# A change to a kernel

A Trainium2 kernel in raw Bass. Each change is traced through the code before it is run; then its result is given, and at the end why.

## The inputs

From the reference program:

~~~python
kernel_name = 'mk_xattn_ffn_d2_seqx_r8_88d656'
~~~

The reference program's inputs, by name, type and shape:

~~~text
x: float32 [8, 128, 128]
ctx_1024: float32 [8, 128, 128]
L0_xattn_Wq: float32 [128, 128]
L0_xattn_Wk: float32 [128, 128]
L0_xattn_Wv: float32 [128, 128]
L0_xattn_gate: float32 [1, 16, 1, 1]
L0_xattn_ln_g: float32 [128]
L0_xattn_ln_b: float32 [128]
L0_xattn_Wp: float32 [128, 128]
L0_xattn_bp: float32 [128]
L0_ffn_router_weight: float32 [16, 128]
L0_ffn_router_bias: float32 [16]
L0_ffn_gate_up_proj: float32 [16, 128, 256]
L0_ffn_gate_up_bias: float32 [16, 256]
L0_ffn_down_proj: float32 [16, 128, 128]
L0_ffn_down_bias: float32 [16, 128]
L1_xattn_Wq: float32 [128, 128]
L1_xattn_Wk: float32 [128, 128]
L1_xattn_Wv: float32 [128, 128]
L1_xattn_Wo: float32 [128, 128]
L1_ffn_gate_w: float32 [128, 8]
L1_ffn_base_wgu: float32 [128, 704]
L1_ffn_base_wd: float32 [352, 128]
L1_ffn_exp_wgu: float32 [8, 128, 704]
L1_ffn_exp_wd: float32 [8, 352, 128]
~~~

## The kernel

This version passes the check below. Parts that the changes do not touch are left out, as marked.

~~~python
from contextlib import ExitStack
import concourse.bass as bass
import numpy as np
from concourse import mybir
F32 = mybir.dt.float32
F32R = mybir.dt.float32r
BF16 = mybir.dt.bfloat16
ALU = mybir.AluOpType
ACT = mybir.ActivationFunctionType
AX_X = mybir.AxisListType.X
P = 128
B = 8
D = 128
H = 16
HD = D // H
GH = 4
G = H // GH
SLOT = P // GH
HB = 4
HALVES = B // HB
HT = HB * P
T = B * P
KEYS = 2 * P
LN_EPS = 1e-5
SCALE = float(HD) ** -0.5
E0, TOP0 = 16, 4
F0 = 128
ALPHA, LIMIT = 1.702, 7.0
E1, TOP1 = 8, 2
F1 = 352
CH1 = [(0, 128), (128, 128), (256, 96)]
# ... lines 32 to 39 stand in the diff
W_WIDTH = {"wv0": D, "wp0": D, "wv1": D, "rw0": E0, "gw1": E1}
W_AT, _at = {}, 0
for _n in W_NAMES:
    W_AT[_n] = _at
    _at += W_WIDTH[_n]
W_LN = _at
W_WO = _at + 2
W_END = W_WO + G * D
R_GATE, R_BP, R_RB, R_END = 0, H, H + D, H + D + E0
def two_layers(nc, x, ctx_t, qk_w, small_w, consts, rows, down_bias, gu_bias, part_sel, ident_bf, experts0, experts1, out):
    with ExitStack() as ctx:
        def sb(name, shape, dt=F32):
            return ctx.enter_context(nc.sbuf_tensor(name, shape, dt))
        def sem(name):
            return ctx.enter_context(nc.semaphore(name))
        ps = ctx.enter_context(nc.psum_tensor("ps", [P, 8, 512], F32))
        resid = sb("resid", [P, B, D])
        ctx_sb = sb("ctx_sb", [P, T])
        qk_hi = sb("qk_hi", [P, 4, G * P], F32R)
        qk_lo = sb("qk_lo", [P, 4, G * P], F32R)
        small = sb("small", [P, W_END])
        cst = sb("cst", [P, C_END])
        row = sb("row", [1, R_END])
# ... lines 63 to 69 stand in the diff
        idb = sb("idb", [P, P], BF16)
        xn = sb("xn", [P, B, D])
        stats = sb("stats", [P, B, 6])
        mv = sb("mv", [P, B, 3])
        rvar = sb("rvar", [P, B])
        rstd = sb("rstd", [P, B])
        x_f = sb("x_f", [P, T])
        x_hi = sb("x_hi", [P, T], F32R)
        x_lo = sb("x_lo", [P, T], F32R)
        c_f = sb("c_f", [P, HT])
        c_hi = sb("c_hi", [P, HT], F32R)
        c_lo = sb("c_lo", [P, HT], F32R)
        vals = sb("vals", [P, 2, HB, H, SLOT])
# ... lines 83 to 89 stand in the diff
        shift = sb("shift", [P, SH, GH, P], F32R)
        rsum = sb("rsum", [P, HB, H])
# ... lines 92 to 100 stand in the diff
        score = [sb(f"score{k}", [P, B, E0 + 8]) for k in range(2)]
        kept = sb("kept", [P, B, E0 + 8])
        tokw = sb("tokw", [P, B, E0])
        tokr = sb("tokr", [P, 2, B, E0])
        wparts = sb("wparts", [P, B, P], BF16)
        wt_bf = sb("wt_bf", [P, T], BF16)
        exp_f = sb("exp_f", [P, 2, 2 * F1])
        exp_d = sb("exp_d", [P, 2, 3 * D])
        exp_hi = sb("exp_hi", [P, 2, 2 * F1], F32R)
# ... lines 110 to 122 stand in the diff
        wt_f = room[:, 5, :]
        glu1 = room[:, 1:3, :].rearrange("p a (s n) -> p (a s) n", s=2)
        acc_sb = x_f
        ident = cst[:, C_ID:C_ID + P]
        qsel, ksel = cst[:, C_QSEL:C_QSEL + 1], cst[:, C_KSEL:C_KSEL + 1]
# ... lines 128 to 131 left out
        wo1 = small[:, W_WO:W_END].rearrange("p (g n) -> p g n", g=G)
        def sems(prefix, names):
            return {n: sem(prefix + n) for n in names.split()}
        loaded = sem("loaded")
        stored = sem("stored")
# ... lines 137 to 144 stand in the diff
            even, odd = stats[:, 0:n, 1:3], stats[:, 0:n, 4:6]
            for b in range(n):
                chain.step(dve.bn_stats(stats[:, b, :], src(b)))
            chain.sync()
            chain.step(dve.tensor_tensor(mv[:, 0:n, 0:2], even, odd, ALU.add))
            chain.step(dve.tensor_tensor(mv[:, 0:n, 2], even[:, :, 0], odd[:, :, 0], ALU.subtract))
            chain.sync()
            chain.step(dve.tensor_scalar(mv[:, 0:n, 1], mv[:, 0:n, 1], 1.0 / D, LN_EPS, ALU.mult, ALU.add))
            chain.step(dve.scalar_tensor_tensor(mv[:, 0:n, 2], mv[:, 0:n, 2], 0.25, mv[:, 0:n, 2], ALU.mult,
                                                ALU.mult))
            chain.step(dve.tensor_scalar(mv[:, 0:n, 0], mv[:, 0:n, 0], 0.5, None, ALU.mult))
            chain.sync()
            chain.step(dve.tensor_tensor(rvar[:, 0:n], mv[:, 0:n, 1], mv[:, 0:n, 2], ALU.add))
            chain.sync()
            dve.reciprocal(rvar[:, 0:n], rvar[:, 0:n]).then_inc(s[var], 1)
        class Chain:
            def __init__(self, eng, counter, base=0, per=None):
                self.eng, self.counter, self.base, self.per, self.n = eng, counter, base, per, 0
            def step(self, ins):
                self.n += 1
                ins.then_inc(self.counter, 1)
            def sync(self):
                self.eng.wait_ge(self.counter, self.base + self.n)
            def close(self):
                assert self.n == self.per, (self.n, self.per)
        block = ctx.enter_context(nc.Block())
# ... lines 171 to 176 stand in the diff
                sp.dma_start(exp_f[:, slot, 0:width], src[:, 0:width]).then_inc(ffn[k][f"wdma{slot}"], 16)
            if what != "gate_up":
                sp.dma_start(exp_d[:, slot, 0:d_width],
                             src[:, width:width + d_width]).then_inc(ffn[k][f"ddma{slot}"], 16)
        @block.sync
        def _(sp):
            for dst, src in ((resid[:], x.rearrange("b t d -> t b d")), (cst[:], consts), (qk_f, qk_w),
                             (ctx_sb[:], ctx_t), (small[:], small_w), (row[:], rows), (db0[:], down_bias), (biases[:], gu_bias),
                             (psel[:], part_sel), (idb[:], ident_bf)):
                sp.dma_start(dst, src).then_inc(loaded, 16)
            for e in range(2):
                fetch_expert(sp, 0, experts0[e], e)
            def block_queries(s, stk0, per_group):
                for g in range(G):
                    sp.wait_ge(s["stk"], stk0 + per_group * g + 1)
                    for j in range(GH):
                        rows_j = slice(SLOT * j, SLOT * (j + 1))
                        sp.dma_start(q_blk[rows_j, g, j, :].bitcast(F32),
                                     q_st[rows_j, g % 2, :].bitcast(F32)).then_inc(s[f"blk{g % 2}"], 16)
            def fetch_experts(k, experts, n):
                s = ffn[k]
                def gate_up(e, slot, src):
                    sp.wait_ge(s["wlo"], e - 1)
                    fetch_expert(sp, k, src, slot, "gate_up")
                def down(e, slot, src):
                    sp.wait_ge(s["wfree"], e - 1)
# ... lines 203 to 216 left out
            sp.wait_ge(ready["zeroed"], 1)
            with sp.Fori(0, HALVES) as i:
                block_queries(a0, i * (3 * G), 3)
# ... lines 220 to 227 stand in the diff
                    fetch_expert(sp, 1, experts1[e], e)
                fetch_experts(1, experts1, E1 + 1)
            last = [a0["res"], ffn[0]["res"], a1["res"], ffn[1]["res"]][STAGES - 1]
            per = [1, 1, 4, 1][STAGES - 1]
            for h in range(2):
                sp.wait_ge(last, per * (h + 1))
                sp.dma_start(out.rearrange("b t d -> t b d")[:, HB * h:HB * (h + 1), :],
                             resid[:, HB * h:HB * (h + 1), :]).then_inc(stored, 16)
            sp.wait_ge(stored, 32)
        LOADED = 16 * 10
        @block.gpsimd
        def _(pool):
# ... lines 240 to 243 left out
            pool.memset(vals[:], 0.0).then_inc(ready["ones"], 1)
            pool.wait_ge(ready["ones"], 2)
            pool.memset(vals[:, :, :, :, HD:HD + 1], 1.0).then_inc(ready["ones"], 1)
# ... lines 247 to 253 left out
            pool.memset(q_blk[:].bitcast(F32), 0.0).then_inc(ready["zeroed"], 1)
            pool.wait_ge(loaded, LOADED)
            with pool.Fori(0, HALVES) as i:
                for n in range(G * HB):
                    pool.wait_ge(a0["max"], i * 32 + 2 * n + 2)
                    if n >= SH:
                        pool.wait_ge(a0["st"], i * 32 + 2 * (n - SH + 1))
                    pool.tensor_tensor(shift[:, n % SH], ident.unsqueeze(1).to_broadcast([P, GH, P]),
                                       neg_max[:, n % SH, :].unsqueeze(2).to_broadcast([P, GH, P]),
                                       ALU.mult).then_inc(a0["shift"], 1)
            def low_parts(s, e, slot, width):
                pool.wait_ge(s["whi"], e + 1)
                pool.tensor_tensor(exp_lo[:, slot, 0:width], exp_f[:, slot, 0:width],
                                   exp_hi[:, slot, 0:width].bitcast(F32), ALU.subtract).then_inc(s["wlo"], 1)
            def weigh(s, n, e, h, unit, at):
                pool.wait_ge(s["glu"], n + 1)
                pool.wait_ge(s["wbc"], e * 2 + h + 1)
                pool.tensor_tensor(unit, unit, wbc[0:unit.shape[0], at, :], ALU.mult).then_inc(s["glw"], 1)
            if STAGES > 1:
# ... lines 273 to 280 left out
                with pool.Fori(0, E0 // 2 - 1) as i:
                    for slot in range(2):
                        expert0(i * 2 + slot, slot, False)
# ... lines 284 to 306 stand in the diff
                    low_parts(s, e, e, 2 * F1)
                def expert1(e, slot, last):
                    for h in range(2):
# ... lines 310 to 314 left out
                with pool.Fori(0, E1 // 2 - 1) as i:
# ... lines 316 to 320 left out
        def _(act):
            def copy(dst, src):
                return act.activation(dst, src, ACT.Copy)
            act.wait_ge(loaded, LOADED)
            act.activation(tanh_gate[:], row[:, R_GATE:R_GATE + H], ACT.Tanh).then_inc(ready["tanh"], 1)
            copy(negid[:], cst[:, C_NEG:C_NEG + P])
            copy(qk_hi[:], qk_f).then_inc(ready["qk_hi"], 1)
            def prelude(s, i, k):
                act.wait_ge(s["var"], i * k + 1)
                act.activation(rstd[:, 0:HB], rvar[:, 0:HB], ACT.Sqrt).then_inc(s["std"], 1)
                copy(c_f[:], ctx_sb[:, bass.ds(i * HT, HT)]).then_inc(s["ctxc"], 1)
                copy(c_hi[:], ctx_sb[:, bass.ds(i * HT, HT)]).then_inc(s["ctxc"], 1)
                act.wait_ge(s["xt"], i + 1)
                copy(x_f[:, 0:HT], ps[:, 0, :]).then_inc(s["xc"], 1)
                copy(x_hi[:, 0:HT], ps[:, 0, :]).then_inc(s["xc"], 1)
            def copy_values(s, base, c):
# ... lines 337 to 347 stand in the diff
                for c in range(2):
                    copy_values(s, i * 2, c)
                act.wait_ge(s["firstp"], i + 1)
                copy(first_b[:], ps[:, 3, :].rearrange("p (b d) -> p b d", b=HB)).then_inc(s["firstb"], 1)
                for n in range(3):
                    round_piece(s, i * 12, n)
                for n in range(G * HB):
                    g, b = divmod(n, HB)
                    for c in range(2):
                        act.wait_ge(s["st"], i * 32 + 2 * n + c + 1)
                        if n >= 2:
                            act.wait_ge(s["pv"], i * 16 + n - 1)
                        act.activation(probs[:, n % 2, c, :], ps[:, 4 + c, :], ACT.Exp,
                                       scale=SCALE).then_inc(s["exp"], 1)
                    for piece in pieces_at(n):
                        round_piece(s, i * 12, piece)
                    if g >= 1 and b == 1:
                        act.wait_ge(s["pv"], i * 16 + 4 * g)
                        copy(heads_t[:, g - 1, :], ps[:, 6 + (g - 1) % 2, :]).then_inc(s["ot"], 1)
                act.wait_ge(s["pv"], i * 16 + 16)
                copy(heads_t[:, G - 1, :], ps[:, 6 + (G - 1) % 2, :]).then_inc(s["ot"], 1)
                act.wait_ge(s["var2"], i + 1)
                act.activation(rstd[:, 0:HB], rvar[:, 0:HB], ACT.Sqrt).then_inc(s["std2"], 1)
                act.wait_ge(s["t2"], i + 1)
                act.activation(ln_t, ps[:, 6, :], ACT.Identity, bias=ln_b, scale=ln_g).then_inc(s["aff"], 1)
            def ffn_prelude(s, k):
                width = 2 * (F0, F1)[k]
                for e in range(2):
                    act.wait_ge(s[f"wdma{e}"], 16)
                    copy(exp_hi[:, e, 0:width], exp_f[:, e, 0:width]).then_inc(s["whi"], 1)
                act.wait_ge(s["var"], 1)
                act.activation(rstd[:], rvar[:], ACT.Sqrt).then_inc(s["std"], 1)
                act.wait_ge(s["xt"], 1)
                both = ps[:, 0:2, :].rearrange("p k n -> p (k n)")
                copy(x_f[:], both).then_inc(s["xc"], 1)
                copy(x_hi[:], both).then_inc(s["xc"], 1)
                act.wait_ge(s["lmax"], 1)
                e = (E0, E1)[k]
                act.activation(logit[:, :, 0:e], logit[:, :, 0:e], ACT.Exp).then_inc(s["e"], 1)
                act.wait_ge(s["wt"], 1)
                both = ps[:, 3:5, :].rearrange("p k n -> p (k n)")
                copy(wt_bf[:], both).then_inc(s["wtc"], 1)
                if k == 0:
                    copy(wt_f[:], both).then_inc(s["wtc"], 1)
            def high_parts(s, i, slot, k, units):
# ... lines 393 to 395 left out
                copy(exp_hi[:, slot, 0:width], exp_f[:, slot, 0:width]).then_inc(s["whi"], 1)
            def weights_copy(s, e, h, at):
                act.wait_ge(s["wb"], e * 2 + h + 1)
                copy(wbc[:, at, :], ps[:, 4 + h, :]).then_inc(s["wbc"], 1)
            def acc_copy(s):
                for h in range(2):
                    act.wait_ge(s["down"], h + 1)
                    copy(acc_sb[:, 512 * h:512 * (h + 1)], ps[:, 6 + h, :]).then_inc(s["acc"], 1)
            if STAGES > 1:
# ... lines 405 to 416 left out
                with act.Fori(0, E0 // 2 - 1) as i:
                    for slot in range(2):
                        expert0(i, slot, False)
                for slot in range(2):
                    expert0(E0 // 2 - 1, slot, True)
# ... lines 422 to 444 stand in the diff
                def silu(e, slot, h, c, m):
                    n = h * 3 + c
                    act.wait_ge(s["gu"], (e * 6 + n) * 2 + 1)
# ... lines 448 to 467 left out
        def _(dve):
            dve.wait_ge(loaded, LOADED)
            dve.wait_ge(ready["qk_hi"], 1)
            dve.tensor_tensor(qk_lo[:], qk_f, qk_hi[:].bitcast(F32), ALU.subtract).then_inc(ready["split"], 1)
            dve.tensor_scalar(up_b[:], biases[:, 1, :], 1.0, None, ALU.add)
            def normalised(s, chain, src, n, std, std_at, done):
                dve.wait_ge(s[std], std_at)
                for b in range(n):
                    dve.tensor_scalar(xn[:, b, :], src(b), mv[:, b, 0:1], rstd[:, b:b + 1], ALU.subtract,
                                      ALU.mult).then_inc(s[done], 1)
            def split_half(s, i):
                dve.wait_ge(s["ctxc"], i * 2 + 2)
                dve.tensor_tensor(c_lo[:], c_f[:], c_hi[:].bitcast(F32), ALU.subtract).then_inc(s["lo"], 1)
                dve.wait_ge(s["xc"], i * 2 + 2)
                dve.tensor_tensor(x_lo[:, 0:HT], x_f[:, 0:HT], x_hi[:, 0:HT].bitcast(F32),
                                  ALU.subtract).then_inc(s["lo"], 1)
            def stack_piece(s, base, per_group, n, blk, skip_first):
                g, kind = divmod(n, per_group)
                dve.wait_ge(s["rnd"], base + n + 1)
                src, hi = ps[:, n % 2, :], rnd[:, n % 2, :].bitcast(F32)
                if kind == 0:
                    if g >= 2:
                        dve.wait_ge(s[f"blk{g % 2}"], blk + 16 * GH * (g // 2))
                    dve.scalar_tensor_tensor(q_st[:, g % 2, :], hi, qsel, src, ALU.mult,
                                             ALU.add).then_inc(s["stk"], 1)
                else:
                    lead = 1 if skip_first and kind == 1 else 0
                    at = (kind - 1) * P
                    dve.scalar_tensor_tensor(
                        k_st[:, g, :, at + lead:at + P],
                        hi.rearrange("p (b k) -> p b k", b=HB)[:, :, lead:], ksel,
                        src.rearrange("p (b k) -> p b k", b=HB)[:, :, lead:], ALU.mult,
                        ALU.add).then_inc(s["stk"], 1)
            with dve.Fori(0, HALVES) as i:
                s = a0
                chain = Chain(dve, s["chain"], i * A0_CHAIN, A0_CHAIN)
                def tile_of_half(b):
                    return resid[:, bass.ds(i * HB + b, 1), :].rearrange("p o d -> p (o d)")
                layer_norm_stats(dve, s, tile_of_half, HB, chain, "var")
                normalised(s, chain, tile_of_half, HB, "std", i + 1, "norm")
# ... lines 508 to 542 left out
                half = resid[:, bass.ds(i * HB, HB), :]
# ... lines 544 to 547 left out
            def ffn_prelude(s, k):
# ... lines 549 to 554 left out
                dve.tensor_tensor(x_lo[:], x_f[:], x_hi[:].bitcast(F32), ALU.subtract).then_inc(s["lo"], 1)
# ... lines 556 to 589 left out
                for part in range(PARTS):
                    cols = wparts[:, :, E0 * part:E0 * part + e]
# ... lines 592 to 600 left out
            def ffn_residual(s):
                for h in range(2):
                    dve.wait_ge(s["tr"], h + 1)
                    half = resid[:, HB * h:HB * (h + 1), :]
                    dve.tensor_tensor(half, half, ps[:, h, :].rearrange("p (b d) -> p b d", b=HB),
                                      ALU.add).then_inc(s["res"], 1)
                dve.wait_ge(s["res"], 2)
            if STAGES > 1:
                s = ffn[0]
                ffn_prelude(s, 0)
                def clamp0(e, h, first=False):
                    at = bass.ds(e, 1)
# ... lines 613 to 620 left out
                def activate0(e, slot, h):
                    dve.wait_ge(s["glw"], e * 2 + h + 1)
                    dve.wait_ge(s["ua"], e * 2 + h + 1)
                    dve.scalar_tensor_tensor(act_f[:, 2 * slot + h, :], up_a[:, h, :], 1.0 - LIMIT,
                                             gate_a[:, h, :], ALU.max, ALU.mult).then_inc(s["act"], 1)
# ... lines 626 to 632 left out
                with dve.Fori(0, E0 // 2 - 1) as i:
                    for slot in range(2):
                        expert0(i * 2 + slot, slot, False)
                for slot in range(2):
# ... lines 637 to 673 stand in the diff
                def activate1(e, slot, h, c, m, routed):
                    n = h * 3 + c
                    at = (6 * slot + n) % 4
                    dve.wait_ge(s["gu"], (e * 6 + n) * 2 + 2)
                    dve.wait_ge(s["glw" if routed else "glu"], e * 6 + n + 1)
                    dve.tensor_tensor(act_f[0:m, at, :], glu1[0:m, at, :], ps[0:m, 2 + n % 2, :],
                                      ALU.mult).then_inc(s["act"], 1)
# ... lines 681 to 690 left out
        def _(pe):
            def mm(dst, lhs, rhs, start=True, stop=True):
                return pe.matmul(dst, lhs, rhs, start=start, stop=stop, skip_group_check=True)
            def three_pass(dst, lhs_hi, lhs_lo, rhs_hi, rhs_lo):
                mm(dst, lhs_hi, rhs_hi, True, False)
                mm(dst, lhs_hi, rhs_lo, False, False)
                return mm(dst, lhs_lo, rhs_hi, False, True)
# ... lines 698 to 700 left out
            def turn(s, count, base, src, n, bank, done):
                for b in range(n):
                    pe.wait_ge(s[count], base + b + 1)
                    ins = pe.transpose(ps[:, bank + b // 4, (b % 4) * P:(b % 4 + 1) * P], src[:, b, :], ident)
                ins.then_inc(s[done], 1)
            def values(s, wv, c, src):
                for b in range(HB):
                    ins = mm(ps[:, 1 + c, b * P:(b + 1) * P], src[:, b * P:(b + 1) * P], wv)
                ins.then_inc(s["v"], 1)
            def project_piece(s, layer, base, per_group, n):
                g, kind = divmod(n, per_group)
                if n >= 2:
                    pe.wait_ge(s["stk"], base + n - 1)
                which, hi, lo = (0, x_hi[:, 0:HT], x_lo[:, 0:HT]) if kind == 0 else \
                    (1, c_hi[:], c_lo[:]) if kind == 1 else (1, x_hi[:, 0:HT], x_lo[:, 0:HT])
                cols = slice(g * P, (g + 1) * P)
                three_pass(ps[:, n % 2, :], qk_hi[:, 2 * layer + which, cols], qk_lo[:, 2 * layer + which, cols],
                           hi, lo).then_inc(s["proj"], 1)
            with pe.Fori(0, HALVES) as i:
# ... lines 720 to 756 left out
                def weigh_values(n):
# ... lines 758 to 760 left out
                    for c in range(2):
                        pe.wait_ge(s["exp"], i * 32 + 2 * n + c + 1)
# ... lines 763 to 766 left out
                    ins.then_inc(s["pv"], 1)
# ... lines 768 to 779 left out
                pe.wait_ge(s["ot"], i * G + G)
# ... lines 781 to 792 left out
            def ffn_prelude(s, k):
                e = (E0, E1)[k]
                turn(s, "norm", 0, xn, B, 0, "xt")
                pe.wait_ge(s["xc"], 2)
                for t in range(B):
                    dst = ps[:, 2, t * e:(t + 1) * e]
                    ins = mm(dst, x_f[:, t * P:(t + 1) * P], w[("rw0", "gw1")[k]], True, k == 1)
                    if k == 0:
                        ins = mm(dst, one_row, row[:, R_RB:R_RB + e], False, True)
                ins.then_inc(s["logit"], 1)
                pe.wait_ge(s["wp"], 1)
                for t in range(B):
                    ins = mm(ps[:, 3 + t // 4, (t % 4) * P:(t % 4 + 1) * P], wparts[:, t, :], idb[:])
                ins.then_inc(s["wt"], 1)
                pe.wait_ge(s["wtc"], 2 - k)
                for h in range(2):
# ... lines 809 to 815 stand in the diff
                tokens = slice(h * 512, (h + 1) * 512)
                for at, b0, read in ((gate, 0, gate_read), (up, 2, up_read)):
                    if read is not None:
                        pe.wait_ge(*read)
                    cols = slice(at, at + m)
                    three_pass(ps[0:m, b0 + bank, :], hi[:, slot, cols], lo[:, slot, cols], x_hi[:, tokens],
                               x_lo[:, tokens]).then_inc(s["gu"], 1)
            def spread_weights(s, e, h):
                mm(ps[:, 4 + h, :], psel[:, bass.ds(e, 1), :].rearrange("p o m -> p (o m)"),
# ... lines 825 to 832 left out
            if STAGES > 1:
# ... lines 834 to 860 left out
                with pe.Fori(0, E0 // 2 - 1) as i:
                    for slot in range(2):
                        expert0(i, slot, False)
                for slot in range(2):
# ... lines 865 to 914 stand in the diff
                def gates1(e, slot, n, first=False):
                    h, c = divmod(n, 3)
                    at, m = CH1[c]
# ... lines 918 to 920 left out
                    gate_up(s, slot, at, F1 + at, m, h, n % 2, *reads)
                def down1(e, i, slot, n, final):
                    h, c = divmod(n, 3)
# ... lines 924 to 959 left out
def kernel(**inputs):
# ... lines 961 to 989 left out
    wo = np.zeros((GH, SLOT, G, D), f32)
# ... lines 991 to 1015 left out
~~~

## The check

Each version is built for the chip and then run in the instruction-level simulator with its race detector on. The run must end, and the outputs must be finite and agree with the reference within bounds. A version can fail by a data race, a semaphore race, a deadlock, NaN or inf, wrong values, a read of memory that it has not written, or a refusal by the build. The simulator fills memory that was never written with NaN and refuses most reads of bytes that still belong to an earlier tile.

## Change 1, to the kernel above

~~~diff
--- before.py
+++ after.py
@@ -32,8 +32,11 @@
 PARTS = 3
 OUTW = D + H
 SH = 3
+UQ = P // 2
+UNITS = B * P // UQ
+POOL_HEADS = 4
 STAGES = 4
-A0_CHAIN, A1_CHAIN = 24, 10
+A0_CHAIN = 24
 C_ID, C_NEG, C_QSEL, C_KSEL, C_ONE, C_GATHER = 0, 128, 256, 257, 258, 258 + P
 C_END = C_GATHER + G * OUTW
 W_NAMES = ["wv0", "wp0", "wv1", "rw0", "gw1"]
@@ -63,7 +66,7 @@
         negid = sb("negid", [P, P], F32R)
         ones = sb("ones", [P, P], F32R)
         ones_but0 = sb("ones_but0", [P, P], F32R)
-        zero_r = sb("zero_r", [P, 512], F32R)
+        zero_r = sb("zero_r", [P, P], F32R)
         tanh_gate = sb("tanh_gate", [1, H])
         db0 = sb("db0", [P, D])
         psel = sb("psel", [P, E0, P], BF16)
@@ -83,7 +86,7 @@
         first_v = sb("first_v", [1, HB, H, HD])
         first_b = sb("first_b", [P, HB, D])
         rnd = sb("rnd", [P, 2, 512], F32R)
-        q_st = sb("q_st", [P, 2, HT], F32R)
+        q_st = sb("q_st", [P, G, HT], F32R)
         q_blk = sb("q_blk", [P, G, GH, HT], F32R)
         k_st = sb("k_st", [P, G, HB, KEYS], F32R)
         neg_max = sb("neg_max", [P, SH, GH])
@@ -92,9 +95,9 @@
         attn = sb("attn", [P, HB, H, HD])
         attn_bf = sb("attn_bf", [P, HB, D], BF16)
         ln_t = attn[:].rearrange("p b h d -> p (b h d)")
-        hmax = sb("hmax", [P, 2, P], F32R)
-        hrec = sb("hrec", [P, 2, P])
-        heads1 = sb("heads1", [P, 2, G, P])
+        hmax = sb("hmax", [P, 2, UQ], F32R)
+        hrec = sb("hrec", [P, 2, UQ])
+        heads1 = sb("heads1", [P, G, P])
         logit = sb("logit", [P, B, E0])
         top8 = sb("top8", [P, B, 8])
         rmax = sb("rmax", [P, B])
@@ -110,13 +113,14 @@
         exp_lo = sb("exp_lo", [P, 2, 2 * F1], F32R)
         biases = sb("biases", [P, 2, E0])
         up_b = sb("up_b", [P, E0])
+        k1 = k_st[:].rearrange("p g b k -> p g (b k)")
         room = sb("room", [P, 6, 1024])
         flat = room[:].rearrange("p a n -> p (a n)")
         qk_f = flat[:, 0:2048].rearrange("p (w n) -> p w n", w=4)
         probs = flat[:, 0:2048].rearrange("p (s c n) -> p s c n", s=2, c=2)
         heads_t = flat[:, 2048:4096].rearrange("p (g n) -> p g n", g=G)
-        hprobs = flat[:, 0:4096].rearrange("p (s h q) -> p s h q", s=2, h=H)
-        hsum = flat[:, 4096:6144].rearrange("p (s h q) -> p s h q", s=2, h=H // 2)
+        hprobs = flat[:, 0:3072].rearrange("p (s h q) -> p s h q", s=3, h=H)
+        hsum = flat[:, 3072:4096].rearrange("p (s h q) -> p s h q", s=2, h=H // 2)
         gate_a, up_a = (room[:, n, :].rearrange("p (s n) -> p s n", s=2) for n in (2, 5))
         wbc = room[:, 0:2, :].rearrange("p a (s n) -> p (a s) n", s=2)
         act_f = room[:, 3:5, :].rearrange("p a (s n) -> p (a s) n", s=2)
@@ -137,8 +141,8 @@
         ready = sems("ready_", "zeroed ones tanh split qk_hi")
         a0 = sems("a0_", "var std norm xt ctxc xc lo v vcopy first firstp firstb proj rnd stk blk0 blk1 qk max shift st "
                          "exp pv ot gat attn var2 std2 norm2 t2 aff wp res chain")
-        a1 = sems("a1_", "var std norm xt ctxc xc lo v vcopy proj rnd stk blk0 blk1 st max nm exp sum rec wts pv ot wo "
-                         "res chain pchain")
+        a1 = sems("a1_", "var std norm xt xc xlo ctxc clo v vcopy proj rnd stk blk0 blk1 blk2 blk3 st max nm exp pairs sum "
+                         "rec wtd wtp pv ot wo res chain")
         ffn = [sems(f"f{k}_", "var std norm xt xc lo logit lmax e tokw wp wt wtc wdma0 wdma1 ddma0 ddma1 wfree whi wlo gu wb wbc "
                               "ga ua glu glw act down acc tr res chain") for k in range(2)]
         def layer_norm_stats(dve, s, src, n, chain, var):
@@ -171,6 +175,7 @@
         def pieces_at(n):
             g, b = divmod(n, HB)
             return [] if g + 1 == G or b > 1 else [3 * (g + 1) + 2] if b else [3 * (g + 1), 3 * (g + 1) + 1]
+        PIECES1 = [(what, half, g) for what, half in (("k", 1), ("q", 0), ("k", 0), ("q", 1)) for g in range(G)]
         def fetch_expert(sp, k, src, slot, what="both"):
             width, d_width = ((2 * F0, D), (2 * F1, 3 * D))[k]
             if what != "down":
@@ -220,8 +225,15 @@
             if STAGES > 1:
                 fetch_experts(0, experts0, E0)
             if STAGES > 2:
-                with sp.Fori(0, HALVES) as i:
-                    block_queries(a1, i * (2 * G), 2)
+                for b in range(B):
+                    sp.wait_ge(a1["stk"], (2 if b < HB else 4) * G)
+                    if b >= HB:
+                        sp.wait_ge(a1["st"], 2 * (b - HB) + 2)
+                    cols = slice((b % HB) * P, (b % HB + 1) * P)
+                    for j in range(GH):
+                        rows_j = slice(SLOT * j, SLOT * (j + 1))
+                        sp.dma_start(q_blk[rows_j, :, j, cols].bitcast(F32),
+                                     q_st[rows_j, :, cols].bitcast(F32)).then_inc(a1[f"blk{b % HB}"], 16)
             if STAGES > 3:
                 for e in range(2):
                     sp.wait_ge(ffn[0]["down"], 2)
@@ -284,23 +296,21 @@
                 for slot in range(2):
                     expert0(E0 - 2 + slot, slot, True)
             if STAGES > 2:
-                with pool.Fori(0, HALVES) as i:
-                    chain = Chain(pool, a1["pchain"], i * (3 * HB), 3 * HB)
-                    for b in range(HB):
-                        pool.wait_ge(a1["exp"], i * HB + b + 1)
-                        if b >= 2:
-                            pool.wait_ge(a1["rec"], i * HB + b - 1)
-                        chain.step(pool.tensor_tensor(hsum[:, b % 2], hprobs[:, b % 2, 0:8, :],
-                                                      hprobs[:, b % 2, 8:16, :], ALU.add))
-                        for k in (4, 2, 1):
-                            chain.sync()
-                            ins = pool.tensor_tensor(hsum[:, b % 2, 0:k, :], hsum[:, b % 2, 0:k, :],
-                                                     hsum[:, b % 2, k:2 * k, :], ALU.add)
-                            if k > 1:
-                                chain.step(ins)
-                            else:
-                                ins.then_inc(a1["sum"], 1)
-                    chain.close()
+                s = a1
+                def pair_sums(u):
+                    pool.wait_ge(s["exp"], u + 1)
+                    if u >= 2:
+                        pool.wait_ge(s["sum"], u - 1)
+                    pool.tensor_tensor(hsum[:, u % 2], hprobs[:, u % 3, 0:H // 2, :], hprobs[:, u % 3, H // 2:H, :],
+                                       ALU.add).then_inc(s["pairs"], 1)
+                pair_sums(0)
+                for u in range(UNITS):
+                    if u + 1 < UNITS:
+                        pair_sums(u + 1)
+                    pool.wait_ge(s["rec"], u + 1)
+                    mine = hprobs[:, u % 3, H - POOL_HEADS:H, :]
+                    pool.tensor_tensor(mine, mine, hrec[:, u % 2, :].unsqueeze(1).to_broadcast([P, POOL_HEADS, UQ]),
+                                       ALU.mult).then_inc(s["wtp"], 1)
             if STAGES > 3:
                 s = ffn[1]
                 for e in range(2):
@@ -337,11 +347,11 @@
                 act.wait_ge(s["v"], base + c + 1)
                 copy(vals[:, c, :, :, 0:HD], ps[:, 1 + c, :].rearrange("p (b h d) -> p b h d", b=HB, h=H)
                      ).then_inc(s["vcopy"], 1)
-            def round_piece(s, base, n):
+            def round_piece(s, base, n, bank=0):
                 act.wait_ge(s["proj"], base + n + 1)
                 if n >= 2:
                     act.wait_ge(s["stk"], base + n - 1)
-                copy(rnd[:, n % 2, :], ps[:, n % 2, :]).then_inc(s["rnd"], 1)
+                copy(rnd[:, n % 2, :], ps[:, bank + n % 2, :]).then_inc(s["rnd"], 1)
             with act.Fori(0, HALVES) as i:
                 s = a0
                 prelude(s, i, 1)
@@ -422,23 +432,42 @@
                 acc_copy(s)
             if STAGES > 2:
                 s = a1
-                with act.Fori(0, HALVES) as i:
-                    prelude(s, i, 1)
-                    copy_values(s, i, 0)
-                    for n in range(2 * G):
-                        round_piece(s, i * (2 * G), n)
-                    for b in range(HB):
-                        act.wait_ge(s["nm"], i * HB + b + 1)
-                        act.activation(hprobs[:, b % 2].rearrange("p h q -> p (h q)"),
-                                       ps[:, 4 * (b % 2):4 * (b % 2) + 4, :].rearrange("p k n -> p (k n)"),
-                                       ACT.Exp, scale=SCALE).then_inc(s["exp"], 1)
-                        if b >= 1:
-                            act.wait_ge(s["pv"], i * HB + b)
-                            copy(heads1[:, (b - 1) % 2].rearrange("p g q -> p (g q)"),
-                                 ps[:, 4 * ((b - 1) % 2), :]).then_inc(s["ot"], 1)
-                    act.wait_ge(s["pv"], i * HB + HB)
-                    copy(heads1[:, (HB - 1) % 2].rearrange("p g q -> p (g q)"),
-                         ps[:, 4 * ((HB - 1) % 2), :]).then_inc(s["ot"], 1)
+                def exponentials(u):
+                    act.wait_ge(s["nm"], u + 1)
+                    if u >= 3:
+                        act.wait_ge(s["pv"], u - 2)
+                    act.activation(hprobs[:, u % 3].rearrange("p h q -> p (h q)"),
+                                   ps[:, 2 * (u % 3):2 * (u % 3) + 2, :].rearrange("p k n -> p (k n)"),
+                                   ACT.Exp, scale=SCALE).then_inc(s["exp"], 1)
+                def weighted_values(b):
+                    act.wait_ge(s["pv"], 2 * b + 2)
+                    if b:
+                        act.wait_ge(s["wo"], b)
+                    copy(heads1[:].rearrange("p g q -> p (g q)"), ps[:, 7, :]).then_inc(s["ot"], 1)
+                for half in range(HALVES):
+                    act.wait_ge(s["v"], half + 1)
+                    copy(vals[:, half, :, :, 0:HD], ps[:, half, :].rearrange("p (b h d) -> p b h d", b=HB, h=H)
+                         ).then_inc(s["vcopy"], 1)
+                act.wait_ge(s["var"], 1)
+                act.activation(rstd[:], rvar[:], ACT.Sqrt).then_inc(s["std"], 1)
+                for n in range(G):
+                    round_piece(s, 0, n, 6)
+                act.wait_ge(s["proj"], G)
+                copy(c_hi[:], ctx_sb[:, 0:HT]).then_inc(s["ctxc"], 1)
+                act.wait_ge(s["xt"], 1)
+                for half in range(HALVES):
+                    copy(x_hi[:, half * HT:(half + 1) * HT], ps[:, 2 + half, :]).then_inc(s["xc"], 1)
+                for n in range(G, 3 * G + 2):
+                    round_piece(s, 0, n, 6)
+                exponentials(0)
+                for n in range(3 * G + 2, 4 * G):
+                    round_piece(s, 0, n, 6)
+                for u in range(UNITS):
+                    if u + 1 < UNITS:
+                        exponentials(u + 1)
+                    if u >= 2 and u % 2 == 0:
+                        weighted_values(u // 2 - 1)
+                weighted_values(B - 1)
             if STAGES > 3:
                 s = ffn[1]
                 ffn_prelude(s, 1)
@@ -637,37 +666,62 @@
                     expert0(E0 - 2 + slot, slot, slot == 1)
                 ffn_residual(s)
             if STAGES > 2:
-                with dve.Fori(0, HALVES) as i:
-                    s = a1
-                    chain = Chain(dve, s["chain"], i * A1_CHAIN, A1_CHAIN)
-                    def tile_of_half(b):
-                        return resid[:, bass.ds(i * HB + b, 1), :].rearrange("p o d -> p (o d)")
-                    layer_norm_stats(dve, s, tile_of_half, HB, chain, "var")
-                    normalised(s, chain, tile_of_half, HB, "std", i + 1, "norm")
-                    split_half(s, i)
-                    for n in range(2 * G):
-                        stack_piece(s, i * (2 * G), 2, n, i * 128, False)
-                    by_head = ps[:].rearrange("p k (j q) -> p q (k j)", j=GH)
-                    def head_max(b):
-                        dve.wait_ge(s["st"], i * HB + b + 1)
-                        dve.tensor_reduce(hmax[:, b % 2, :], by_head[:, :, H * (b % 2):H * (b % 2) + H], AX_X,
-                                          ALU.max).then_inc(s["max"], 1)
-                    head_max(0)
-                    head_max(1)
-                    for b in range(HB):
-                        dve.wait_ge(s["sum"], i * HB + b + 1)
-                        dve.reciprocal(hrec[:, b % 2, :], hsum[:, b % 2, 0, :]).then_inc(s["rec"], 1)
-                        dve.wait_ge(s["rec"], i * HB + b + 1)
-                        dve.tensor_tensor(hprobs[:, b % 2], hprobs[:, b % 2],
-                                          hrec[:, b % 2, :].unsqueeze(1).to_broadcast([P, H, P]),
-                                          ALU.mult).then_inc(s["wts"], 1)
-                        dve.wait_ge(s["wo"], i * HB + b + 1)
-                        tile = tile_of_half(b)
-                        dve.tensor_tensor(tile, tile, ps[:, 4 * (b % 2) + 1, 0:D], ALU.add).then_inc(s["res"], 1)
-                        if b + 2 < HB:
-                            head_max(b + 2)
-                    dve.wait_ge(s["res"], i * HB + HB)
-                    chain.close()
+                s = a1
+                chain = Chain(dve, s["chain"])
+                def stack1(n):
+                    what, half, g = PIECES1[n]
+                    dve.wait_ge(s["rnd"], n + 1)
+                    if what == "q" and half == 1 and g == 0:
+                        for b in range(HB):
+                            dve.wait_ge(s[f"blk{b}"], 16 * GH)
+                    dst, sel = (q_st[:, g, :], qsel) if what == "q" else (k1[:, g, half * HT:(half + 1) * HT], ksel)
+                    dve.scalar_tensor_tensor(dst, rnd[:, n % 2, :].bitcast(F32), sel, ps[:, 6 + n % 2, :], ALU.mult,
+                                             ALU.add).then_inc(s["stk"], 1)
+                def head_max(u):
+                    dve.wait_ge(s["st"], u + 1)
+                    if u >= 2:
+                        dve.wait_ge(s["nm"], u - 1)
+                    scores = ps[:, 2 * (u % 3):2 * (u % 3) + 2, :].rearrange("p k (a q) -> p q (k a)", q=UQ)
+                    dve.tensor_reduce(hmax[:, u % 2, :], scores, AX_X, ALU.max).then_inc(s["max"], 1)
+                def add_batch(b):
+                    dve.wait_ge(s["wo"], b + 1)
+                    dve.tensor_tensor(resid[:, b, :], resid[:, b, :], ps[:, 6, 0:D], ALU.add).then_inc(s["res"], 1)
+                layer_norm_stats(dve, s, lambda b: resid[:, b, :], B, chain, "var")
+                for n in range(2):
+                    stack1(n)
+                normalised(s, chain, lambda b: resid[:, b, :], B, "std", 1, "norm")
+                for n in range(2, G):
+                    stack1(n)
+                dve.wait_ge(s["ctxc"], 1)
+                dve.tensor_tensor(c_lo[:], ctx_sb[:, 0:HT], c_hi[:].bitcast(F32), ALU.subtract).then_inc(s["clo"], 1)
+                for half in range(HALVES):
+                    dve.wait_ge(s["xc"], half + 1)
+                    cols = slice(half * HT, (half + 1) * HT)
+                    dve.tensor_tensor(x_lo[:, cols], ps[:, 2 + half, :], x_hi[:, cols].bitcast(F32),
+                                      ALU.subtract).then_inc(s["xlo"], 1)
+                for n in range(G, 3 * G):
+                    stack1(n)
+                head_max(0)
+                stack1(3 * G)
+                head_max(1)
+                for n in range(3 * G + 1, 4 * G):
+                    stack1(n)
+                for u in range(UNITS):
+                    if u + 2 < UNITS:
+                        head_max(u + 2)
+                    dve.wait_ge(s["sum"], u + 1)
+                    if u >= 2:
+                        dve.wait_ge(s["wtp"], u - 1)
+                    dve.reciprocal(hrec[:, u % 2, :], ps[:, 2 * (u % 3), 0:UQ]).then_inc(s["rec"], 1)
+                    dve.wait_ge(s["rec"], u + 1)
+                    mine = hprobs[:, u % 3, 0:H - POOL_HEADS, :]
+                    dve.tensor_tensor(mine, mine,
+                                      hrec[:, u % 2, :].unsqueeze(1).to_broadcast([P, H - POOL_HEADS, UQ]),
+                                      ALU.mult).then_inc(s["wtd"], 1)
+                    if u >= 3 and u % 2 == 1:
+                        add_batch((u - 3) // 2)
+                add_batch(B - 1)
+                dve.wait_ge(s["res"], B)
             if STAGES > 3:
                 s = ffn[1]
                 ffn_prelude(s, 1)
@@ -809,7 +863,7 @@
                     if k == 0:
                         mm(ps[:, 6 + h, :], db0[:], wt_f[:, h * 512:(h + 1) * 512], True, False)
                     else:
-                        mm(ps[:, 6 + h, :], zero_r[:, 0:P], zero_r[:], True, False)
+                        mm(ps[:, 6 + h, :], zero_r[:], x_hi[:, 0:512], True, False)
                 pe.wait_ge(s["lo"], 1)
             def gate_up(s, slot, gate, up, m, h, bank, gate_read=None, up_read=None):
                 hi, lo = exp_hi, exp_lo
@@ -865,50 +919,100 @@
                     expert0(E0 // 2 - 1, slot, slot == 1)
                 ffn_end(s)
             if STAGES > 2:
-                with pe.Fori(0, HALVES) as i:
-                    s = a1
-                    turn(s, "norm", i * HB, xn, HB, 0, "xt")
-                    pe.wait_ge(s["ctxc"], i * 2 + 2)
-                    values(s, w["wv1"], 0, c_f)
-                    pe.wait_ge(s["vcopy"], i + 1)
-                    pe.wait_ge(s["lo"], i * 2 + 2)
-                    for n in range(2 * G):
-                        project_piece(s, 1, i * (2 * G), 2, n)
-                    def head_scores(b):
-                        if b >= 2:
-                            pe.wait_ge(s["res"], i * HB + b - 1)
-                        for g in range(G):
-                            if b == 0:
-                                pe.wait_ge(s[f"blk{g % 2}"], i * 128 + 64 * (g // 2 + 1))
-                            ins = mm(ps[:, 4 * (b % 2) + g, :].rearrange("p (j q) -> p j q", j=GH),
-                                     k_st[:, g, b, 0:P], q_blk[:, g, :, b * P:(b + 1) * P], True, False)
-                        ins.then_inc(s["st"], 1)
-                    def less_max(b):
-                        pe.wait_ge(s["max"], i * HB + b + 1)
-                        for g in range(G):
-                            ins = mm(ps[:, 4 * (b % 2) + g, :].rearrange("p (j q) -> p j q", j=GH), negid[:],
-                                     hmax[:, b % 2, :].unsqueeze(1).to_broadcast([P, GH, P]), False, True)
-                        ins.then_inc(s["nm"], 1)
-                    pe.wait_ge(s["stk"], i * (2 * G) + 2 * G)
-                    head_scores(0)
-                    head_scores(1)
-                    less_max(0)
-                    less_max(1)
+                s = a1
+                def project1(n):
+                    what, half, g = PIECES1[n]
+                    if n >= 2:
+                        pe.wait_ge(s["stk"], n - 1)
+                    if what == "k":
+                        which, hi, lo = 3, c_hi[:], c_lo[:]
+                        if half == 0 and g == 0:
+                            pe.wait_ge(s["clo"], 1)
+                    else:
+                        cols = slice(half * HT, (half + 1) * HT)
+                        which, hi, lo = 2, x_hi[:, cols], x_lo[:, cols]
+                        if g == 0:
+                            pe.wait_ge(s["xlo"], half + 1)
+                    cols = slice(g * P, (g + 1) * P)
+                    three_pass(ps[:, 6 + n % 2, :], qk_hi[:, which, cols], qk_lo[:, which, cols],
+                               hi, lo).then_inc(s["proj"], 1)
+                def head_scores(u):
+                    b, r = divmod(u, 2)
+                    if u == 0:
+                        pe.wait_ge(s["stk"], 3 * G)
+                        pe.wait_ge(s["xlo"], 2)
+                    if r == 0:
+                        pe.wait_ge(s[f"blk{b % HB}"], 16 * GH * (b // HB + 1))
+                    if u >= 3:
+                        pe.wait_ge(s["rec"], u - 2)
+                    at = (b % HB) * P + r * UQ
+                    for g in range(G):
+                        ins = mm(ps[:, 2 * (u % 3) + g // 2, (g % 2) * GH * UQ:(g % 2 + 1) * GH * UQ
+                                    ].rearrange("p (j q) -> p j q", j=GH),
+                                 k1[:, g, b * P:(b + 1) * P], q_blk[:, g, :, at:at + UQ], g % 2 == 0, False)
+                    ins.then_inc(s["st"], 1)
+                def less_max(u):
+                    pe.wait_ge(s["max"], u + 1)
+                    for k in range(2):
+                        ins = mm(ps[:, 2 * (u % 3) + k, :].rearrange("p (a q) -> p a q", q=UQ), negid[:],
+                                 hmax[:, u % 2, :].unsqueeze(1).to_broadcast([P, H // 2, UQ]), False, True)
+                    ins.then_inc(s["nm"], 1)
+                def head_sum(u):
+                    pe.wait_ge(s["pairs"], u + 1)
+                    for h in range(H // 2):
+                        ins = mm(ps[:, 2 * (u % 3), 0:UQ], ident, hsum[:, u % 2, h, :], h == 0, h == H // 2 - 1)
+                    ins.then_inc(s["sum"], 1)
+                def weigh_values1(u):
+                    b, r = divmod(u, 2)
+                    if u == 0:
+                        pe.wait_ge(s["stk"], 4 * G)
+                        pe.wait_ge(s["vcopy"], 2)
+                    elif r == 0:
+                        pe.wait_ge(s["ot"], b)
+                    pe.wait_ge(s["wtd"], u + 1)
+                    pe.wait_ge(s["wtp"], u + 1)
+                    for g in range(G):
+                        for j in range(GH):
+                            ins = mm(ps[SLOT * j:SLOT * (j + 1), 7, g * P + r * UQ:g * P + (r + 1) * UQ],
+                                     vals[:, b // HB, b % HB, GH * g + j, :], hprobs[:, u % 3, GH * g + j, :])
+                    ins.then_inc(s["pv"], 1)
+                def project_out(b):
+                    pe.wait_ge(s["ot"], b + 1)
+                    if b:
+                        pe.wait_ge(s["res"], b)
+                    for g in range(G):
+                        ins = mm(ps[:, 6, 0:D], heads1[:, g, :], wo1[:, g, :], g == 0, g == G - 1)
+                    ins.then_inc(s["wo"], 1)
+                for half in range(HALVES):
                     for b in range(HB):
-                        pe.wait_ge(s["wts"], i * HB + b + 1)
-                        for g in range(G):
-                            for j in range(GH):
-                                ins = mm(ps[SLOT * j:SLOT * (j + 1), 4 * (b % 2), g * P:(g + 1) * P],
-                                         vals[:, 0, b, GH * g + j, :], hprobs[:, b % 2, GH * g + j, :])
-                        ins.then_inc(s["pv"], 1)
-                        pe.wait_ge(s["ot"], i * HB + b + 1)
-                        for g in range(G):
-                            ins = mm(ps[:, 4 * (b % 2) + 1, 0:D], heads1[:, b % 2, g, :], wo1[:, g, :],
-                                     g == 0, g == G - 1)
-                        ins.then_inc(s["wo"], 1)
-                        if b + 2 < HB:
-                            head_scores(b + 2)
-                            less_max(b + 2)
+                        at = (half * HB + b) * P
+                        ins = mm(ps[:, half, b * P:(b + 1) * P], ctx_sb[:, at:at + P], w["wv1"])
+                    ins.then_inc(s["v"], 1)
+                for n in range(G):
+                    project1(n)
+                turn(s, "norm", 0, xn, B, 2, "xt")
+                for n in range(G, 3 * G):
+                    project1(n)
+                pe.wait_ge(s["vcopy"], 2)
+                head_scores(0)
+                head_scores(1)
+                for n in (12, 13):
+                    project1(n)
+                less_max(0)
+                for n in (14, 15):
+                    project1(n)
+                for u in range(UNITS):
+                    if u + 2 < UNITS:
+                        head_scores(u + 2)
+                    if u + 1 < UNITS:
+                        less_max(u + 1)
+                    if u >= 3 and u % 2 == 1:
+                        project_out((u - 3) // 2)
+                    head_sum(u)
+                    if u >= 1:
+                        weigh_values1(u - 1)
+                weigh_values1(UNITS - 1)
+                project_out(B - 1)
             if STAGES > 3:
                 s = ffn[1]
                 ffn_prelude(s, 1)
~~~

### Trace

1. Hunks in diff order.
   - Constants: `UQ`=64, `UNITS`=16, `POOL_HEADS`=4; `A1_CHAIN` goes.
   - `zero_r` shrinks to [P,P]; `q_st` grows to G slots; `hmax`, `hrec` and `heads1` shrink.
   - `k1` views `k_st`; `hprobs` becomes three slots and `hsum` two, in `room`.
   - a1 semaphores: `xlo`, `clo`, `blk2`, `blk3`, `pairs`, `wtd`, `wtp` are new; `lo`, `wts`, `pchain` go.
   - `PIECES1`: k half 1, q half 0, k half 0, q half 1.
   - SP copies query blocks per batch.
   - Pool: pair sums, and 4 of 16 head multiplies.
   - ACT: `bank` argument, value copies, 16 pieces, exponentials, `heads1`.
   - DVE: the whole batch's norm, stacking, maxima, reciprocals, residual.
   - PE: `ffn_prelude` zeroing with `x_hi`; a1 is unrolled, with values in banks 0,1, turn in 2,3, pieces in 6,7, scores in 0..5, `pv` in 7 and `wo` in 6.

2. Space. `q_st` adds 2*512*4 = 4096 bytes per partition. `zero_r` frees 384*4 = 1536, `hmax` and `hrec` 512 each, `heads1` 2048. The net is -512 bytes. `hprobs` needs 3*16*64 = 3072 words and `hsum` 2*8*64 = 1024; both match their slices.

3. Can `zero_r[:]` by `x_hi[:, 0:512]` give anything but zero? Both are F32R, `x_hi` is written under `xc` and PE has done `pe.wait_ge(s["xc"], 2)`, so finite times zero is zero. The memset of `zero_r` is in left-out lines.

4. Pieces. Piece 0 is k half 1 and reads `c_hi`/`c_lo` without a new load. After a0's second trip these hold context half i=1 (`copy(c_hi[:], ctx_sb[:, bass.ds(i * HT, HT)])`), and no printed ffn line writes them, so the operand is right. `c_hi` is replaced after `act.wait_ge(s["proj"], G)`, once pieces 0..3 have read it. `c_lo` follows `ctxc`, and piece 8 waits `clo`. Piece n reuses bank 6+n%2 after `stk` >= n-1, so piece n-2 has been read by DVE, which itself follows ACT through `rnd`. The two readers of one bank are therefore ordered.

5. Query blocks. SP's b=0..3 wait `stk` 8 (k half 1 and q half 0); b=4..7 wait 16 and `st` 2(b-4)+2, the last score reading those columns. Piece 12 overwrites `q_st` only after blk0..3 each reach 64, four copies of 16. Counts from b=4..7 cannot fill that early, since they need `stk` 16. Off-diagonal zeros in `q_blk` are untouched.

6. Start-up order. PE: pieces 0..3, turn, 4..11, scores 0 and 1, 12, 13, `less_max(0)`, 14, 15. DVE: `head_max(0)`, piece 12, `head_max(1)`, then 13..15. Piece 14 needs `stk` 13, meaning stack 12, which precedes `head_max(1)` on DVE. ACT does pieces up to 13, then `exponentials(0)` on `nm` 1, which PE issues after piece 13. No cycle appears.

7. Steady loop, u=3. PE: `head_scores(5)` writes banks 4,5 after `rec` >= 3, so unit 2's sum has been read. `less_max(4)` waits max 5, issued by DVE at u=2. `project_out(0)` waits `ot` 1, issued by ACT at u=2 after `pv` 2, which PE raised at u=2. `head_sum(3)` waits `pairs` 4, which implies the exponential has read the bank. `weigh_values1(2)` waits `wtd`/`wtp` 3. At the end, u=15 runs `project_out(6)` and `weigh_values1(14)`; then unit 15, `ot` 8, `res` 7 and `project_out(7)` follow. The counts close.

8. Buffer reuse. `hprobs` slot u%3 waits `pv` u-2 (unit u-3). `hsum` slot waits `sum` u-1 (unit u-2). `hmax` waits `nm` u-1. `hrec` waits `wtp` u-1 for Pool; DVE's own earlier read is covered because `sum` u+1 comes after PE waited `wtd` u-1. Pool's heads 12..15 and DVE's 0..11 are disjoint, and both follow the pair sum through `rec`.

9. Accumulation flags. `head_scores` starts on g%2==0: the first clears the bank, the second writes the other 256 columns with clear bits and overwrites. `less_max` then adds over 512 columns. The PSUM page of the Trainium skill allows this because the columns are disjoint. Operand legality: Pool touches only SBUF, and the new DVE two-tensor reads have one PSUM input each.

10. The stage boundary. The removed PE block opened with `turn(s, "norm", i * HB, xn, HB, 0, "xt")`, so PE could not touch bank 0 until DVE had raised a1's `norm`. DVE raises `norm` after `ffn_residual`, which ends with `dve.wait_ge(s["res"], 2)`. PE's wait on a1's `norm` protected banks 0 and 1.

11. What stands first now? After `ffn_end(s)` PE defines functions and runs `ins = mm(ps[:, half, b * P:(b + 1) * P], ctx_sb[:, at:at + P], w["wv1"])`. It has no wait: `ctx_sb` and `small` are loaded constants. It writes banks 0 and 1 in all 128 partitions.

12. Who still uses those banks? `ffn_residual(ffn[0])` waits `s["tr"]` h+1 and reads `ps[:, h, :]`, h=0 and 1, into `resid`. `tr` is PE's own increment that hands the transposed result over. With `tr` at 2 PE goes straight on, while DVE has just begun reading bank 0 over 512 fp32 columns, then bank 1. The signal that these adds raise is `ffn[0]["res"]`, and no printed PE line waits on it. The body of `ffn_end` is among left-out lines 825 to 832, so a closing wait there cannot be excluded. The replaced code did not need one.

13. Consequence, if nothing there closes it: a matmul writes bank 0 while VectorE reads it. The PSUM page of the Trainium skill says two engines on one bank and quadrant at once collide, with no arbitration. ACT's `vcopy` reads the overwritten banks, but that does not order DVE's read either.

14. Other early accesses at the boundary: piece 0 writes bank 6, last read by `acc_copy`, whose `acc` must precede the turn-back; ACT's `vals` writes follow a0's `pv`. `rstd` waits `var`. These stay ordered on the printed lines.

15. Weighing. The steady pipeline, counts, space and flags hold. The riskiest new access is the values matmul into banks 0 and 1, which no longer follows the residual add of the previous stage. No printed line closes it. The forecast is a data race there, with the unseen `ffn_end` as the remaining doubt.

Verdict before the run: it fails with a data race (chance of passing: 36 in 100).

### Result

The version failed with a data race.

~~~text
PsumBankConflict: PSUM bank conflict (core 0): PE WRITE(ps) and the earlier DVE READ(ps) both use PSUM bank 0, partitions 0-31, and nothing orders them: the earlier instruction is DVE instruction #315 and engine PE is only synchronized with DVE instructions through #314.
Prior Instruction I-1971 : DVE TensorTensor wait:S[f0_tr]>=1 out=[dt.float32@resid_set:[[1024, 128], [1, 512]]] in=[dt.float32@resid_set:[[1024, 128], [1, 512]], dt.float32@ps_set:[[4096, 128], [1, 512]]] op=AluOpType.add  update:S[f0_res]++1
Current Instruction I-3237 :  PE Matmult out=[dt.float32@ps_set:[[4096, 128], [1, 128]]] in=[dt.float32@small_set+256:[[922, 128], [1, 128]], dt.float32@ctx_sb_set:[[1024, 128], [1, 128]]] start_tensor_calc=True stop_tensor_calc=True tile_size=(128, 128) tile_position=(0, 0) 
~~~

## Trying a fix

Step 12 found it: DVE instruction #315 (I-1971, waiting f0_tr) is the bank 0 read, PE's I-3237 the values matmul, and PE's knowledge stops at #314. PE needs f0_res before each bank; the wait inside the values loop also covers bank 1's same slip.

~~~diff
--- before.py
+++ after.py
@@ -985,4 +985,5 @@
                     ins.then_inc(s["wo"], 1)
                 for half in range(HALVES):
+                    pe.wait_ge(ffn[0]["res"], half + 1)
                     for b in range(HB):
                         at = (half * HB + b) * P
~~~

`ffn_residual` raises `res` once per half after reading that half's bank, so counts 1 and 2 order both reads before the matmuls. DVE reaches these adds without needing anything from the third stage, so no cycle arises, and no space changes. The remaining risk is a later fault hidden by this first one, in the pipeline or in left-out lines; the recounted waits make that less likely than a pass. Chance of passing: 85 in 100.

The patched version passed the check.

The pass confirms that the two waits on `ffn[0]["res"]` close the reported race, and the check found no later fault behind it; the patched version was not run on a chip. The patch cures the fault: count 1 covers bank 0 and count 2 covers bank 1. It gives up the overlap of each half's value matmuls with the residual add that reads the same bank; the rest of the change stands.

## Why change 1 failed

The rule that decides the case is on the PSUM page of the Trainium skill: two engines that use one bank and quadrant must be ordered. Before the change, `turn(s, "norm", i * HB, xn, HB, 0, "xt")` opened the stage, and its wait on a1's `norm`, raised after `dve.wait_ge(s["res"], 2)` in `ffn_residual`, protected both banks. That page says that the hardware does not arbitrate and that colliding reads mostly return wrong data, so on a chip the result could be wrong if the two overlap; not run there.

The trace in hindsight. The forecast of a data race was right. Steps 10 to 13 decided it. The result settles the doubt of step 12 about the left-out `ffn_end`: nothing there orders PE after the add. The pass of the patched version agrees with this.

Step 9 is false in "the new DVE two-tensor reads have one PSUM input each": the `c_lo` subtraction and the `hprobs` product read two SBUF tensors. Each read has at most one PSUM input, so the legality it concludes stands.

Step 3 rested partly on left-out lines. Step 14 is false in "These stay ordered on the printed lines": no printed PE line waits on `ffn[0]["acc"]`, so the order of piece 0's write to bank 6 after `acc_copy` rests on left-out lines.

To carry over. When a stage's first PSUM write is hoisted ahead of the wait that used to open the stage, check which other engine may still read or write that bank and quadrant for the stage before, and whether any remaining wait orders the write after that access.
